# A change to a kernel

A Trainium2 kernel in raw Bass for eight cores. Each change is traced through the code before it is run; then its result is given, and at the end why.

## The inputs

From the reference program:

~~~python
kernel_name = 'mk_adj_preln_d2_adj_r2_8a7747'
~~~

The reference program's inputs, by name, type and shape, before any split over the cores:

~~~text
x: float32 [1354, 128]
adj: float32 [1354, 1354]
L0_gnn_weight: float32 [128, 128]
L0_gnn_bias: float32 [128]
L1_gnn_Wq: float32 [1024, 128]
L1_gnn_Wk: float32 [1024, 128]
L1_gnn_Wv: float32 [1024, 128]
L1_gnn_Wo: float32 [128, 1024]
~~~

## The kernel

This version passes the check below. Parts that the changes do not touch are left out, as marked.

~~~python
import struct
import concourse.bass as bass
from concourse import mybir
from contextlib import ExitStack
F32 = mybir.dt.float32
F16 = mybir.dt.float16
ALU = mybir.AluOpType
ACT = mybir.ActivationFunctionType
AX_X = mybir.AxisListType.X
N, D, H = 1354, 128, 8
P = 128
CORES = 8
C = D * H
HEADS = D // CORES
EXTRA = 96
TILES = -(-N // P)
# ... lines 17 to 19 left out
PADN = TILES * P
ROWPAD = TILES * ROWS
LEADROWS = 11
OUTROWS = 170
MINE = 182
HALF = MINE // 2
# ... lines 26 to 30 left out
Z = 4
ZW = D // Z
# ... lines 33 to 35 left out
MAX_NORM = 1.0 - 0.004
ARTANH_CLIP = 1.0 - 2.0 ** -23
ARTANH_MAX_NORM = 3.1063029
SCALE = float(D) ** -0.5
# ... lines 40 to 46 stand in the diff
ADDED_AT = EDGES[2] - ADDED
EXP_COLS = [(a, b - a) for a, b in zip(EDGES, EDGES[1:])]
SUMW = 339
SUM_COLS = [(c * SUMW, min(SUMW, N - c * SUMW)) for c in range(4)]
SLOTS = 3
LAST_BLOCK, EDGE = divmod(D + (HEADS - 1) * N, D)
LAST_COLS = [(max(0, g * SLOTS * D - EDGE), min(N, (g + 1) * SLOTS * D - EDGE)) for g in range(4)]
# ... lines 54 to 56 left out
VROW = H + 1
LEAD = 4
WARM_COLS = 4 * [BANK] + 5 * [2 * D] + 3 * [D] + 3 * [2 * D]
EXTRA_SUMS = ((0, 2), (2, 6), (6, TILES))
EXPS_AFTER = ((6,), (2, 5, 6))
# ... lines 62 to 68 stand in the diff
GROUPS = (0, P // 2)
SPLIT_ROWS = 4 * H
SCORE_ROWS = P // 2
MAX_ROWS = SCORE_ROWS - 1
# ... lines 73 to 75 left out
LAST_LAG = 2
QUIET = (HEADS - 1) * TILES - LEAD
OUT_ROWS = [HALF, LAST_BLOCK - HALF]
EARLY_ROWS = 64
# ... lines 80 to 90 stand in the diff
def stream_at(h):
    return LEADROWS * D + (h - 1) * N
def queries(h):
    return (0, N) if h else (N - EXTRA, EXTRA)
def order_of_maxima():
    order = [(h, s) for h in range(1, HEADS + 1) for s in range(TILES)]
# ... lines 97 to 101 left out
def parts_before(h):
    return len(EXTRA_TILES) + (h - 1) * 2 * TILES if h else 0
def lag_at(g):
    return max(LAST_LAG, LAG - max(0, g - QUIET + 1))
# ... lines 106 to 111 stand in the diff
    ctx = ExitStack()
    with ctx:
        def sb(name, shape, dt=F32):
# ... lines 115 to 117 left out
        def sem(name):
            return ctx.enter_context(nc.semaphore(name))
        q_split = nc.dram_tensor("q_split", (2 * H, STREAM), F16, kind="Internal").ap()
        k_split = nc.dram_tensor("k_split", (2 * H, STREAM), F16, kind="Internal").ap()
# ... lines 122 to 125 left out
        adj = adj_sb[:].rearrange("p (t n) -> p t n", t=TILES)
        ring = sb("ring", [P, TILES * N])
        probs = [ring[:, t * N:(t + 1) * N] for t in range(TILES)]
# ... lines 129 to 146 left out
        x_rows = sb("x_rows", [P, TILES, D])
# ... lines 148 to 164 left out
        block_t = sb("block_t", [P, Z, MINE])
        carry_sb = sb("carry_sb", [P, 2 * Z])
        v_stage = [sb(f"v_stage{k}", [P, D * VROW]) for k in range(2)]
        neg_adj_max = sb("neg_adj_max", [P, TILES])
        key_weight = sb("key_weight", [P, TILES])
        neg_row_top = sb("neg_row_top", [P, 1])
        neg_top = sb("neg_top", [P, 1])
# ... lines 172 to 178 stand in the diff
        wo_sb = sb("wo_sb", [P, H, D])
        earlier_sb = sb("earlier_sb", [P, 2])
        ident = sb("ident", [P, P])
        wpair_sb = sb("wpair_sb", [P, H, D // 2])
        diff = [sb(f"diff{b}", [P, LEAD_PAIRS]) for b in range(2)]
        q_ops = [sb(f"q_ops{b}", [P, PADN], F16) for b in range(3)]
        k_ops = [sb(f"k_ops{b}", [P, PADN], F16) for b in range(3)]
        pair_ops = [sb(f"pair_ops{b}", [P, LEAD_PAIRS], F16) for b in range(3)]
# ... lines 187 to 194 left out
        o_rows = [sb(f"o_rows{i}", [P, VROW, D]) for i in range(2)]
        recip_sum = sb("recip_sum", [P, 2, D])
        o_t = sb("o_t", [P, H, MINE])
        y_rows = mine_sup
        s_ps = ps("s_ps", [P, 4, BANK])
# ... lines 200 to 205 stand in the diff
        proj_bank = [t_ps[:, b, :] for b in range(3)] + [o_ps[:]] + [s_ps[:, b, :] for b in range(3)]
        dot_ps = o_ps[:, 0:TILES]
        adj_ps = s_ps[:, 3, :]
        x_loaded, w0_loaded, bias_loaded, w_loaded = sem("x_loaded"), sem("w0_loaded"), sem("bias_loaded"), sem("w_loaded")
        adj_loaded = [sem(f"adj_loaded{i}") for i in range(3)]
        adj_mine_loaded, mine_loaded, wo_loaded = sem("adj_mine_loaded"), sem("mine_loaded"), sem("wo_loaded")
        ident_set, pads_set, ones_set, o_pads_set = sem("ident_set"), sem("pads_set"), sem("ones_set"), sem("o_pads_set")
        stat_set, dve_step = sem("stat_set"), sem("dve_step")
        stat_ready, stat_done, scaled = sem("stat_ready"), sem("stat_done"), sem("scaled")
        rows_ready, rows_turned, rows_t_ready = sem("rows_ready"), sem("rows_turned"), sem("rows_t_ready")
        own_squared, mine_ready, mine_turned, kept_ready, blocks_ready = sem("own_squared"), sem("mine_ready"), sem("mine_turned"), sem("kept_ready"), sem("blocks_ready")
# ... lines 217 to 223 stand in the diff
        v_stored = [sem(f"v_stored{i}") for i in range(len(STORES))]
        ops_loaded = [sem(f"ops_loaded{b}") for b in range(3)]
        v_loaded = [sem(f"v_loaded{b}") for b in range(2)]
        neg_max_placed = [sem(f"neg_max_placed{b}") for b in range(2)]
        diff_ready, relu_ready = sem("diff_ready"), sem("relu_ready")
        singles_ready, singles_maxed = sem("singles_ready"), sem("singles_maxed")
        evens_ready, pairs_maxed = sem("evens_ready"), sem("pairs_maxed")
        neg_max_ready = sem("neg_max_ready")
        shifted_ready, exp_done = sem("shifted_ready"), sem("exp_done")
        first_ready, first_done = sem("first_ready"), sem("first_done")
# ... lines 234 to 240 stand in the diff
        PADS = 3 * 5 + 4
        def ops_of(h):
            return 8 * 16 * (h // 3 + 1)
# ... lines 244 to 247 left out
        def after_tile(h, i):
            ahead, s = h + 1 + (i + LEAD) // TILES, (i + LEAD) % TILES
            return (ahead, s) if ahead <= HEADS else None
        def pairs_of(m):
            return LEAD_PAIRS if m < len(FIRST_MAXIMA) else PAIRS
        def max_ps(m):
            first = m <= TILES
# ... lines 255 to 261 stand in the diff
        def tile_behind(h, i):
            g = (h - 1) * TILES + i + 1
            return (1 + g // TILES, g % TILES) if g < HEADS * TILES else None
        def pairs_beside(h, i):
            before = tile_before(h, i)
            return after_tile(*before) if before else FIRST_MAXIMA[-1]
        def quiet_before(h, i):
            return max(0, (h - 1) * TILES + i - QUIET)
        def placing(h, g):
            row = q_ops[h % 3][g + MAX_ROWS:g + SCORE_ROWS, :]
            return (row[:, 0:ROWS * TILES], neg_max[h % 2][0:ROWS, :]) if h else (row[:, 0:EXTRA], neg_max[0][0:EXTRA, 0:1])
        MAXIMA = order_of_maxima()
# ... lines 274 to 276 left out
        def _(sp):
            sp.dma_start(x_rows[:], x.rearrange("(p t) d -> p t d", t=TILES)).then_inc(x_loaded, 16)
            sp.dma_start(w0_sb[:, 0:D], w0_t).then_inc(w0_loaded, 16)
            sp.dma_start(bias_b[:], bias.to_broadcast([P, D])).then_inc(bias_loaded, 16)
            sp.dma_start(adj_mine_sb, adj_mine.rearrange("(p t) r -> p t r", t=TILES)).then_inc(adj_mine_loaded, 16)
            sp.dma_start(mine_x[0:HALF, :, :], x_mine.rearrange("(s p) d -> p s d", s=2)).then_inc(mine_loaded, 16)
            sp.dma_start(carry_sb[:], carry.to_broadcast([P, 2 * Z])).then_inc(mine_loaded, 16)
            sp.dma_start(wqk_sb, wqk.rearrange("p (w h j) -> p w h j", w=2, h=H)).then_inc(w_loaded, 16)
            sp.dma_start(wv_sb, wv).then_inc(w_loaded, 16)
            for i, (t0, t1) in enumerate(((0, 4), (4, 8), (8, TILES))):
                sp.dma_start(adj[:, t0:t1, :], adj_t.rearrange("(p t) n -> p t n", t=TILES)[:, t0:t1, :]).then_inc(adj_loaded[i], 16)
            sp.dma_start(wo_sb[:], wo.rearrange("p (h d) -> p h d", h=H)).then_inc(wo_loaded, 16)
            sp.dma_start(earlier_sb[:], earlier).then_inc(wo_loaded, 16)
            def load_keys(h, g):
                b, first = h % 3, stream_at(h)
                for r in (g, g + 2 * H):
                    sp.dma_start(k_ops[b][r:r + 2 * H, 0:N], k_split[:, first:first + N]).then_inc(ops_loaded[b], 16)
            def load_operands(h):
                b, first = h % 3, stream_at(h)
# ... lines 296 to 299 left out
                for g in GROUPS:
                    sp.dma_start(q_ops[b][g:g + SPLIT_ROWS, 0:n], q_src).then_inc(ops_loaded[b], 16)
# ... lines 302 to 306 left out
                for r in (0, 2 * H):
                    sp.dma_start(pair_ops[b][r:r + 2 * H, :], pair_split[:, first // 2:first // 2 + LEAD_PAIRS]).then_inc(ops_loaded[b], 16)
                load_keys(h, GROUPS[0])
            def load_v(h):
                b, first = h % 2, stream_at(h)
                src = v_rows[first:first + LASTROW, :].rearrange("(p t) c -> p (t c)", t=TILES)
                sp.dma_start(v_sb[b][0:FULL, :], src).then_inc(v_loaded[b], 16)
                sp.dma_start(v_sb[b][FULL:ROWS, 0:VROW], v_rows[first + LASTROW:first + N, :]).then_inc(v_loaded[b], 16)
# ... lines 315 to 358 left out
            for h in range(1, HEADS + 1):
                sp.wait_ge(shifted_ready, parts_before(h))
# ... lines 361 to 371 left out
                if h == HEADS - 2:
# ... lines 373 to 375 left out
                    sp.dma_start(o_rows[0][0:1, :, D - EXTRA:D], blocks[0:1, :, D - EXTRA:D]).then_inc(o_early, 16)
                    sp.dma_start(o_rows[0][1:HALF, :, :], blocks[1:HALF, :, :]).then_inc(o_early, 16)
                elif h == HEADS - 1:
                    for early in (HEADS - 3, HEADS - 2):
                        sp.wait_ge(sums_stored[early % 2], stored_of(early))
                    sp.dma_start(o_rows[1][0:LATE_BLOCK - HALF, :, :], blocks[HALF:LATE_BLOCK, :, :]).then_inc(o_loaded, 16)
                elif h == HEADS:
                    c0, w = SUM_COLS[3]
# ... lines 384 to 386 left out
                    sp.dma_start(o_rows[1][LATE_BLOCK - HALF:OUT_ROWS[1], :, :], blocks[LATE_BLOCK:LAST_BLOCK, :, :]).then_inc(o_loaded, 16)
            for n, (i, rows, _) in enumerate(Y_PARTS):
                first, last = (max(r, LEADROWS) if i == 0 else min(r, OUTROWS + LEADROWS - HALF) for r in (rows.start, rows.stop))
                at = i * HALF - LEADROWS
                sp.wait_ge(y_added, n + 1)
                sp.dma_start(out[at + first:at + last, :], y_rows[first:last, i, :]).then_inc(out_stored, 16)
            sp.wait_ge(out_stored, 16 * len(Y_PARTS))
        @block.gpsimd
        def _(pool):
            nc.gpsimd.memset(ident[:], 0.0).then_inc(ident_set, 1)
# ... lines 397 to 400 left out
            nc.gpsimd.memset(o_rows[0][:], 1.0).then_inc(o_pads_set, 1)
# ... lines 402 to 407 left out
            pads = [buf[:, N:PADN] for buf in k_ops] + [buf[:].bitcast(F32) for buf in q_ops + pair_ops] + [buf[:] for buf in v_sb + part_max]
            for part in pads:
                nc.gpsimd.memset(part, 0.0).then_inc(pads_set, 1)
            nc.gpsimd.memset(o_t[:], 0.0).then_inc(o_pads_set, 1)
            pool.wait_ge(xt_ready, len(ROW_BANKS))
            tt, ts = nc.gpsimd.tensor_tensor, nc.gpsimd.tensor_scalar
            A = slice(0, ROWS)
# ... lines 415 to 449 stand in the diff
            def weigh_v(h):
                pool.wait_ge(v_loaded[h % 2], 32 * (h // 2 + 1))
                rows = v_sb[h % 2][A, 0:TILES * VROW].rearrange("p (t c) -> p t c", c=VROW)
                tt(rows, rows, key_weight[A, :].unsqueeze(2).to_broadcast([ROWS, TILES, VROW]), ALU.mult).then_inc(v_weighted, 1)
            pool.wait_ge(key_weight_ready, 1)
            for h in range(2):
                weigh_v(h)
            for c, (t0, t1) in enumerate(EXTRA_TILES):
                pool.wait_ge(exp_done, c + 1)
                part = probs_extra[A, t0:t1, :]
                tt(part, part, adj[A, t0:t1, N - EXTRA:N], ALU.mult).then_inc(extra_probs, 1)
            for h in range(1, HEADS + 1):
# ... lines 462 to 468 stand in the diff
        M = slice(0, HALF)
        def st(name, n=TILES):
            return stat[A, at_stat[name], 0:n]
# ... lines 472 to 485 left out
        def _(act):
# ... lines 487 to 492 left out
            def load_table(func):
                act.wait_ge(ones_set, 3)
                if tables[0]:
                    act.wait_ge(table_loaded, tables[0])
                tables[0] += 1
# ... lines 498 to 504 stand in the diff
            exps = [0]
            def next_exp(parts=2):
                for _ in range(min(parts, 2 * TILES - exps[0])):
                    exp_part(exps[0] // 2, exps[0] % 2)
                    exps[0] += 1
            for b, t0, n in ROW_BANKS:
                act.wait_ge(rows_turned, b + 1)
                nc.scalar.activation(rows_t[:, t0:t0 + n, :], s_ps[:, b, 0:n * D].rearrange("p (t r) -> p t r", r=D)[:, :, 0:ROWS],
# ... lines 513 to 530 left out
            for i in range(n):
                nc.scalar.activation(xt[A, t0 + i, 0:D], t_ps[A, b, i * D:(i + 1) * D], ACT.Copy,
                                     scale=stat[A, at_stat["c1"], t0 + i:t0 + i + 1]).then_inc(xt_last, 1)
# ... lines 534 to 547 left out
            for z in range(1, Z):
                nc.scalar.activation(block_t[:, z, :].rearrange("p (s r) -> p s r", s=2),
                                     s_ps[:, 2, 0:2 * D].rearrange("p (s r) -> p s r", r=D)[:, :, 0:HALF], ACT.Relu,
                                     scale=carry_sb[:, Z + z:Z + z + 1]).then_inc(kept_ready, 1)
# ... lines 552 to 563 left out
            def relu_diff(h, s):
                m = TURN[h, s]
                act.wait_ge(diff_ready, m + 1)
                if m >= 2:
                    act.wait_ge(pairs_maxed, m - 1)
                nc.scalar.activation(diff[m % 2][:, 0:pairs_of(m)], max_ps(m)[0][0], ACT.Relu).then_inc(relu_ready, 1)
# ... lines 570 to 572 left out
                for c in range(7):
                    high_part(k, c)
                    if c in EXPS_AFTER[k]:
                        next_exp()
# ... lines 577 to 583 stand in the diff
                for i in range(2):
                    for p in range(2):
                        if LOW_AT[i][p] == k:
                            copy_turned(i, p)
            for u, (h, s) in enumerate(FIRST_MAXIMA):
                relu_diff(h, s)
                next_exp(2 if u < 2 else 1)
                if u == TILES + 2:
                    act.wait_ge(neg_top_ready, 1)
                    act.wait_ge(adj_max_ready, TILES)
                    nc.scalar.activation(key_weight[A, :], neg_adj_max[A, :], ACT.Exp, bias=neg_top[A], scale=-2.0).then_inc(key_weight_ready, 1)
                    for c, (t0, t1) in enumerate(EXTRA_TILES):
                        act.wait_ge(shifted_ready, c + 1)
                        nc.scalar.activation(probs_extra[A, t0:t1, :], t_ps[A, c, 0:(t1 - t0) * EXTRA].rearrange("p (t u) -> p t u", u=EXTRA),
                                             ACT.Exp, scale=SCALE).then_inc(exp_done, 1)
            for h in range(1, HEADS + 1):
                for i in range(TILES):
                    if h >= 2:
                        act.wait_ge(tile_summed, sums_before(h - 1) + i + 1)
                    elif i == TILES - 1:
                        act.wait_ge(tile_summed, 1)
                    if (h, i) == (1, LATE_TILE):
# ... lines 606 to 620 stand in the diff
                    copy_turned_at((h - 1) * TILES + i - QUIET)
            copy_turned_at(LAST_QUIET)
            act.wait_ge(tile_summed, sums_before(HEADS + 1))
# ... lines 624 to 626 left out
        def _(dve):
# ... lines 628 to 638 left out
            tt, ts, stt = nc.vector.tensor_tensor, nc.vector.tensor_scalar, nc.vector.scalar_tensor_tensor
            recip = nc.vector.reciprocal
# ... lines 641 to 647 left out
            for b, t0, n in ROW_BANKS:
                stt(out=centred[A, t0:t0 + n, :], in0=st("mean2")[:, t0:t0 + n].unsqueeze(2).to_broadcast([ROWS, n, D]), scalar=-0.5,
                    in1=x_rows[A, t0:t0 + n, :], op0=ALU.mult, op1=ALU.add).then_inc(rows_ready, 1)
# ... lines 651 to 731 left out
            for b, t0, n in ROW_BANKS[:-1]:
                tt(xt[A, t0:t0 + n, 0:D], t_ps[A, b, 0:n * D].rearrange("p (t d) -> p t d", d=D),
                   st("c1")[:, t0:t0 + n].unsqueeze(2).to_broadcast([ROWS, n, D]), ALU.mult).then_inc(xt_ready, 1)
            def adj_maximum(t):
                dve.wait_ge(adj_loaded[t // 4], 16)
                nc.vector.tensor_reduce(neg_adj_max[A, t:t + 1], adj[A, t, :], AX_X, ALU.max, negate=True).then_inc(adj_max_ready, 1)
# ... lines 738 to 747 left out
            for s in range(2):
                stt(out=mine_sup[M, s, :], in0=bias_b[M, :], scalar=own("w")[:, s:s + 1], in1=s_ps[M, s, 0:D],
                    op0=ALU.mult, op1=ALU.add).then_inc(sup_ready, 1)
# ... lines 751 to 780 left out
            for s in range(2):
                ts(mine_h[M, s, :], mine_x[M, s, :], own_mv[M, s, 0:1], own("r")[:, s:s + 1], ALU.subtract, ALU.mult).then_inc(mine_ready, 1)
            dve.wait_ge(mine_turned, 1)
            ts(block_t[:, 0, :].rearrange("p (s r) -> p s r", s=2),
               s_ps[:, 0, 0:2 * D].rearrange("p (s r) -> p s r", r=D)[:, :, 0:HALF], 0.0, None, ALU.max).then_inc(blocks_ready, 1)
            dve.wait_ge(blocks_ready, 1)
            for z in range(1, Z):
                dve.wait_ge(kept_ready, z)
                stt(out=block_t[:, z, 0:MINE - 1], in0=block_t[:, 0, 1:MINE], scalar=carry_sb[:, z:z + 1],
                    in1=block_t[:, z, 0:MINE - 1], op0=ALU.mult, op1=ALU.add).then_inc(blocks_ready, 1)
            def low_part(k, c):
                n = BLOCKS[k][1]
                dve.wait_ge(high_done, 7 * k + c + 1)
                part = stage[k][c // 2]
                tt(part[0:n, low_rows(c), :], bank_of(k, c)[0:n, :].rearrange("p (h j) -> p h j", j=D if c < 4 else D // 2),
                   part[0:n, high_rows(c), :], ALU.subtract).then_inc(low_done, 1)
# ... lines 797 to 802 left out
            def single_maximum(h, s):
                m = TURN[h, s]
                dve.wait_ge(singles_ready, m + 1)
                nc.vector.reduce_max(part_max[h % 2][:, s, 1:2], max_ps(m)[0][2], AX_X).then_inc(singles_maxed, 1)
            def pair_maximum(h, s):
                m = TURN[h, s]
                dve.wait_ge(evens_ready, m + 1)
                dve.wait_ge(relu_ready, m + 1)
                d = diff[m % 2][:, 0:pairs_of(m)]
                nc.vector.tensor_tensor_reduce(out=d, in0=max_ps(m)[0][1], in1=d, scale=1.0, scalar=LOWEST, op0=ALU.add, op1=ALU.max,
                                               accum_out=part_max[h % 2][:, s, 0:1]).then_inc(pairs_maxed, 1)
            def join_parts(h):
                b, n = h % 2, max_tiles(h)
                dve.wait_ge(singles_maxed, TURN[h, n - 1] + 1)
                dve.wait_ge(pairs_maxed, TURN[h, n - 1] + 1)
                if h >= 2:
                    dve.wait_ge(neg_max_placed[b], placed_of(h - 2))
# ... lines 820 to 827 stand in the diff
                tt(probs[t][A, c0:c0 + w], third_ps[(h * TILES + t) % 2][A, 0:w], adj[A, t, c0:c0 + w], ALU.mult).then_inc(vec_probs, 1)
            def copy_sums(h):
                dve.wait_ge(tile_summed, sums_before(h + 1))
                if h >= 1:
# ... lines 832 to 845 stand in the diff
                stt(out=o_t[:, heads, at:at + n], in0=turn_ps[:, heads, 0:n], scalar=earlier_sb[:, 0:1], in1=o_t[:, heads, at:at + n],
                    op0=ALU.mult, op1=ALU.add).then_inc(o_t_high, 1)
            def copy_turned_at(k):
                for i in range(2):
                    for p in range(2):
                        if HIGH_AT[i][p] == k:
                            copy_turned(i, p)
            def add_residual(n):
                dve.wait_ge(y_ready, n + 1)
                i, rows, y = Y_PARTS[n]
                tt(y_rows[rows, i, :], mine_x[rows, i, :], y[rows, :], ALU.add).then_inc(y_added, 1)
            for u, (h, s) in enumerate(FIRST_MAXIMA[:1 + TILES]):
# ... lines 858 to 860 left out
                if u == 1:
                    dve.wait_ge(adj_max_ready, TILES)
                    nc.vector.tensor_reduce(neg_row_top[A], neg_adj_max[A], AX_X, ALU.min).then_inc(row_top_ready, 1)
# ... lines 864 to 868 left out
                elif u == 8:
                    dve.wait_ge(top_spread, 1)
                    ts(neg_top[:], adj_ps[:, P:P + 1], 2.0, None, ALU.mult).then_inc(neg_top_ready, 1)
# ... lines 872 to 880 left out
            for h in range(1, HEADS + 1):
                for i in range(TILES):
                    ahead, pairs, before = after_tile(h, i), pairs_beside(h, i), tile_before(h, i)
                    if before:
                        third_product(*before)
                    if i == (LAG if h < HEADS else LAST_LAG) - 1:
                        copy_sums(h - 1)
                    if ahead:
                        single_maximum(*ahead)
                    if pairs:
# ... lines 891 to 904 stand in the diff
            add_residual(0)
            dve.wait_ge(last_turned, 1)
            turned = t_ps[:, 0, 0:SLOTS * P].rearrange("p (k g c) -> p c g k", k=SLOTS, g=4)
            link(ts(last_sum[:], turned[:, H, :, :], LEAST_SUM, None, ALU.max))
            link(recip(last_sum[:], last_sum[:]))
            at = LEADROWS + LAST_BLOCK
            link(tt(last_normed[:].rearrange("p h (g k) -> p h g k", k=SLOTS), turned[:, 0:H, :, :],
                    last_sum[:].unsqueeze(1).to_broadcast([P, H, 4, SLOTS]), ALU.mult))
            link(ts(o_t[:, :, at:at + 4 * SLOTS], last_normed[:], earlier_sb[:, 1:2], None, ALU.mult))
            part = o_t[:, :, at - 1:at - 1 + 4 * SLOTS]
            stt(out=part, in0=last_normed[:], scalar=earlier_sb[:, 0:1], in1=part, op0=ALU.mult, op1=ALU.add).then_inc(last_placed, 1)
# ... lines 916 to 918 left out
        def _(pe):
            mm = nc.tensor.matmul
# ... lines 921 to 965 left out
            pe.wait_ge(wpair_ready, 1)
            def project(k, c, z):
                r0, n = BLOCKS[k]
                bank = bank_of(k, c)[0:n, :]
                if c < 5:
                    width = D if c < 4 else D // 2
                    cols = slice(z * width // Z, (z + 1) * width // Z)
# ... lines 973 to 976 left out
            pe.wait_ge(blocks_ready, 1)
            for c in range(2):
                project(0, c, 0)
            for c in range(5):
                for z in range(1 if c < 2 else 0, Z):
                    if c == 0:
                        pe.wait_ge(blocks_ready, z + 1)
# ... lines 984 to 992 left out
            def max_queries(h, s, g):
                rows = slice(g, g + MAX_ROWS)
                return q_ops[h % 3][rows, s::TILES] if h else q_ops[0][rows, 0:P]
            def diff_scores(h, s):
# ... lines 997 to 1000 left out
                if m >= ago:
                    pe.wait_ge(relu_ready, m - ago + 1)
# ... lines 1003 to 1005 left out
                mm(diff_ps, max_queries(h, s, GROUPS[0]), pair_ops[h % 3][0:MAX_ROWS, 0:pairs_of(m)], start=True, stop=True).then_inc(diff_ready, 1)
            def single_scores(h, s):
                m = TURN[h, s]
                (_, _, single_ps), ago = max_ps(m)
                if m >= ago:
                    pe.wait_ge(singles_maxed, m - ago + 1)
                g = GROUPS[1]
                mm(single_ps, max_queries(h, s, g), k_ops[h % 3][g:g + MAX_ROWS, 2 * pairs_of(m):N], start=True, stop=True).then_inc(singles_ready, 1)
            def even_scores(h, s):
                m = TURN[h, s]
                (_, even_ps, _), ago = max_ps(m)
                if m >= ago:
                    pe.wait_ge(pairs_maxed, m - ago + 1)
                g = GROUPS[1]
                mm(even_ps, max_queries(h, s, g), k_ops[h % 3][g:g + MAX_ROWS, 0:2 * pairs_of(m):2], start=True, stop=True).then_inc(evens_ready, 1)
            def shifted_third(h, t, c):
                b = h % 2
# ... lines 1023 to 1030 stand in the diff
                    pe.wait_ge(vec_probs, weighed_before(h) + t - 1)
                c0, w = EXP_COLS[c]
# ... lines 1033 to 1040 stand in the diff
            def add_adjacency(h, t):
                if h == 1:
                    pe.wait_ge(ident_half_set, 1)
                    pe.wait_ge(adj_split, t + 1)
                c0, w = EXP_COLS[1]
                for part in range(2):
                    ins = mm(t_ps[:, 1, ADDED_AT - c0:w], ident_half[0:ROWS, :], adj_halves[0:ROWS, t, part * ADDED:(part + 1) * ADDED],
                             start=False, stop=part == 1)
                ins.then_inc(shifted_ready, 1)
            def weighted_sum(h, t):
                b = h % 2
                if t == 0:
# ... lines 1053 to 1060 stand in the diff
                    ins = mm(o_ps[32 * c:32 * c + VROW, at:at + w], v_sb[b][0:ROWS, t * VROW:(t + 1) * VROW],
                             probs[t][0:ROWS, c0:c0 + w], start=t == 0, stop=t == TILES - 1)
                ins.then_inc(tile_summed, 1)
            def extra_scores():
                pe.wait_ge(relu_ready, 1 + TILES)
                pe.wait_ge(singles_maxed, 1 + TILES)
                pe.wait_ge(pairs_maxed, 1 + TILES)
# ... lines 1068 to 1070 left out
                for c, (t0, t1) in enumerate(EXTRA_TILES):
                    for t in range(t0, t1):
                        ins = mm(t_ps[:, c, (t - t0) * EXTRA:(t - t0 + 1) * EXTRA], k_ops[0][0:SCORE_ROWS, t::TILES], q_ops[0][0:SCORE_ROWS, 0:EXTRA],
                                 start=True, stop=True)
                    ins.then_inc(shifted_ready, 1)
            def extra_sum(k):
                if k == 0:
                    pe.wait_ge(v_weighted, 1)
                t0, t1 = EXTRA_SUMS[k]
                pe.wait_ge(extra_probs, 1 + max(c for c, (first, _) in enumerate(EXTRA_TILES) if first < t1))
                for t in range(t0, t1):
                    ins = mm(o_ps[0:VROW, 0:EXTRA], v_sb[0][0:ROWS, t * VROW:(t + 1) * VROW], probs_extra[0:ROWS, t, :],
# ... lines 1083 to 1100 stand in the diff
                    weigh_output(0, [head for head in range(H) if WEIGH_AT[head] == k])
# ... lines 1102 to 1107 stand in the diff
                    ins = mm(y[rows, :], o_t[:, h, i * HALF + rows.start:i * HALF + rows.stop], wo_sb[:, h, :], start=h == 0, stop=h == H - 1)
                if h == H - 1:
                    ins.then_inc(y_ready, 1)
            pe.wait_ge(pads_set, PADS)
            for u, (h, s) in enumerate(FIRST_MAXIMA):
                diff_scores(h, s)
                single_scores(h, s)
                if u == len(FIRST_MAXIMA) - 1:
                    shifted_third(1, 0, 0)
# ... lines 1117 to 1123 left out
                if u == 3:
                    pe.wait_ge(row_top_ready, 1)
                    nc.tensor.transpose(adj_ps[0:1, 0:ROWS], neg_row_top[0:ROWS, :], ident[0:ROWS, 0:ROWS]).then_inc(top_turned, 1)
                elif u == 6:
                    pe.wait_ge(ones_set, 3)
                    pe.wait_ge(top_found, 1)
                    mm(adj_ps[:, P:P + 1], ones_row[:], top_one[:], start=True, stop=True).then_inc(top_spread, 1)
# ... lines 1131 to 1140 stand in the diff
                        diff_scores(*ahead)
                        single_scores(*ahead)
                    shifted_third(h, i, 2)
                    if pairs:
                        even_scores(*pairs)
# ... lines 1146 to 1152 stand in the diff
                    finish_sums(LAST_QUIET)
            pe.wait_ge(edge_placed, 16)
            mm(o_ps[0:VROW, 0:EDGE], ident[0:VROW, 0:VROW], o_edge[:], start=True, stop=True).then_inc(edge_added, 1)
            pe.wait_ge(exp_done, parts_before(HEADS + 1))
            weigh_output(1, range(0, TURN_HEADS))
            pe.wait_ge(sums_copied, HEADS + 1)
            for k in range(SLOTS):
                ins = nc.tensor.transpose(t_ps[:, 0, k * P:(k + 1) * P], o_last[:, k * P:(k + 1) * P], ident[:])
# ... lines 1161 to 1164 left out
def kernel(x, adj, L0_gnn_weight, L0_gnn_bias, L1_gnn_Wq, L1_gnn_Wk, L1_gnn_Wv, L1_gnn_Wo):
# ... lines 1166 to 1168 left out
    x, adj = np.asarray(x), np.asarray(adj)
# ... lines 1170 to 1203 left out
~~~

## The check

Each version is built for the chip and then run in the instruction-level simulator with its race detector on. The run must end, and the outputs must be finite and agree with the reference within bounds. A version can fail by a data race, a semaphore race, a deadlock, NaN or inf, wrong values, a read of memory that it has not written, or a refusal by the build. The simulator fills memory that was never written with NaN and refuses most reads of bytes that still belong to an earlier tile.

## Change 1, to the kernel above

~~~diff
--- before.py
+++ after.py
@@ -40,7 +40,6 @@
 BANK = 512
 PAIRS = 422
 LEAD_PAIRS = BANK
-POOLW_LAST = 420
 EDGES = (0, BANK, N - BANK, N)
 ADDED = 120
 LOWEST_ADDED = -60000.0
@@ -62,7 +61,6 @@
 MAXIMA_AFTER = ((4, 4), (1, 3, 4))
 EARLY_MAXIMA = 3
 EARLY_HALVES = 3
-EARLY_SHIFTS = -(-EARLY_HALVES // 2)
 EXTRA_TURN = 4
 LATE_TILE = 3
 V_TURN = 9
@@ -80,11 +78,10 @@
 NORM_HEADS = 2
 NORMS = H // NORM_HEADS
 LAST_QUIET = HEADS * TILES - QUIET
-RECIP_AT = (0, 9)
-NORM_AT = (1, 10)
-TURN_AT = (3, 12)
-LOW_AT = ((5, 7), (13, LAST_QUIET))
-HIGH_AT = ((6, 8), (14, LAST_QUIET))
+DIVISORS_AT = (1, 9)
+TURN_AT = (2, 10)
+LOW_AT = ((5, 6), (13, 14))
+HIGH_AT = ((6, 7), (14, LAST_QUIET))
 WEIGH_AT = (10, 11, 12, 13, 14, 14, LAST_QUIET, LAST_QUIET)
 TURN_HEADS = H // 2
 LATE_BLOCK = (D + (HEADS - 2) * N) // D
@@ -106,6 +103,9 @@
 def sums_beside(h, i):
     g = (h - 1) * TILES + i
     return [(1 + n // TILES, n % TILES) for n in range(max(0, g - lag_at(g - 1)), g - lag_at(g) + 1)]
+def normed_heads(p):
+    first = TURN_HEADS * (p % 2) + NORM_HEADS * (p // 2)
+    return slice(first, first + NORM_HEADS)
 def sums_before(h):
     return 1 + (h - 1) * TILES if h else 0
 def build_block(nc, x, x_mine, adj_t, adj_mine, w0_t, bias, carry, wqk, wv, wo, earlier, out):
@@ -172,7 +172,7 @@
         top_one = sb("top_one", [1, 1])
         ident_half = sb("ident_half", [P, P], F16)
         adj_score = [sb(f"adj_score{b}", [P, ADDED]) for b in range(2)]
-        adj_halves = adj[:, :, ADDED_AT:EDGES[2]].bitcast(F16)
+        adj_halves = x_rows[:].rearrange("p t d -> p (t d)")[:, 0:TILES * ADDED].bitcast(F16).rearrange("p (t a) -> p t a", a=2 * ADDED)
         adj_shift = sb("adj_shift", [P, TILES])
         table_scratch = sb("table_scratch", [1, 1])
         ones_row = sb("ones_row", [1, P])
@@ -200,6 +200,7 @@
         t_ps = ps("t_ps", [P, 3, BANK])
         o_ps = ps("o_ps", [P, BANK])
         turn_ps = s_ps[:, 0:2, :].rearrange("p b (h r) -> p (b h) r", r=D)
+        divisor_ps = s_ps[:, 2, D:2 * D]
         Y_PARTS = [(0, slice(0, HALF), s_ps[:, 2, 0:D]), (1, slice(0, EARLY_ROWS), t_ps[:, 1, 0:D]), (1, slice(EARLY_ROWS, HALF), s_ps[:, 3, 0:D])]
         pair_ps = t_ps[:, 0:2, :].rearrange("p b c -> p (b c)")
         third_ps = [t_ps[:, 2, :], s_ps[:, 3, :]]
@@ -217,7 +218,7 @@
         w0_ready, mx_ready, mx_squared, dots_ready = sem("w0_ready"), sem("mx_ready"), sem("mx_squared"), sem("dots_ready")
         xt_ready, xt_last, sup_ready, support_ready = sem("xt_ready"), sem("xt_last"), sem("sup_ready"), sem("support_ready")
         adj_max_ready, top_turned, top_found, top_spread, adj_shift_ready = sem("adj_max_ready"), sem("top_turned"), sem("top_found"), sem("top_spread"), sem("adj_shift_ready")
-        row_top_ready, neg_top_ready, v_weighted, key_weight_ready, ident_half_set, adj_scored, adj_high, adj_split, wpair_ready, table_loaded = sem("row_top_ready"), sem("neg_top_ready"), sem("v_weighted"), sem("key_weight_ready"), sem("ident_half_set"), sem("adj_scored"), sem("adj_high"), sem("adj_split"), sem("wpair_ready"), sem("table_loaded")
+        row_top_ready, neg_top_ready, v_weighted, key_weight_ready, ident_half_set, adj_scored, adj_clipped, adj_high, adj_split, wpair_ready, table_loaded = sem("row_top_ready"), sem("neg_top_ready"), sem("v_weighted"), sem("key_weight_ready"), sem("ident_half_set"), sem("adj_scored"), sem("adj_clipped"), sem("adj_high"), sem("adj_split"), sem("wpair_ready"), sem("table_loaded")
         e_ready = sem("e_ready")
         proj_done, high_done, low_done = sem("proj_done"), sem("high_done"), sem("low_done")
         qk_stored = [[sem(f"qk_stored{i}_{w}") for w in range(3)] for i in range(len(STORES))]
@@ -234,7 +235,7 @@
         vec_probs, side_probs, pool_probs, extra_probs = sem("vec_probs"), sem("side_probs"), sem("pool_probs"), sem("extra_probs")
         tile_summed, sums_copied = sem("tile_summed"), sem("sums_copied")
         sums_stored = [sem(f"sums_stored{b}") for b in range(2)]
-        o_early, o_loaded, recip_ready, normed = sem("o_early"), sem("o_loaded"), sem("recip_ready"), sem("normed")
+        o_early, o_loaded, divisors_turned, recip_ready, normed = sem("o_early"), sem("o_loaded"), sem("divisors_turned"), sem("recip_ready"), sem("normed")
         edge_placed, edge_added, last_turned, last_placed = sem("edge_placed"), sem("edge_added"), sem("last_turned"), sem("last_placed")
         o_turned, o_t_low, o_t_high, y_ready, y_added, out_stored = sem("o_turned"), sem("o_t_low"), sem("o_t_high"), sem("y_ready"), sem("y_added"), sem("out_stored")
         block = ctx.enter_context(nc.Block())
@@ -255,7 +256,7 @@
             n, a = pairs_of(m), t_ps if first and m % 2 else s_ps
             return (a[:, 0, 0:n], a[:, 1, 0:n], a[:, 2, 0:N - 2 * n]), 2 if first or m == TILES + 1 else 1
         def pool_queries(h, i):
-            return POOLW_LAST if (h, i) == (HEADS, TILES - 1) else ADDED_AT
+            return ADDED_AT if after_tile(h, i) else EDGES[1]
         def tile_before(h, i):
             g = (h - 1) * TILES + i - 1
             return (1 + g // TILES, g % TILES) if g >= 0 else None
@@ -415,35 +416,40 @@
             def shift_adj(t):
                 pool.wait_ge(adj_max_ready, t + 1)
                 ts(adj_shift[A, t:t + 1], neg_adj_max[A, t:t + 1], 2.0, 1.0, ALU.mult, ALU.mult).then_inc(adj_shift_ready, 1)
-            for t in range(EARLY_SHIFTS):
-                shift_adj(t)
-            pool.wait_ge(adj_shift_ready, EARLY_SHIFTS)
+            def score_adj(t):
+                pool.wait_ge(adj_loaded[t // 4], 16)
+                pool.wait_ge(adj_shift_ready, t + 1)
+                if t >= 2:
+                    pool.wait_ge(adj_split, t - 1)
+                ts(adj_score[t % 2][A, :], adj[A, t, ADDED_AT:EDGES[2]], neg_adj_max[A, t:t + 1], 2.0 / SCALE, ALU.add, ALU.mult).then_inc(adj_scored, 1)
+            def split_adj(t):
+                score, high, low = adj_score[t % 2][A, :], adj_halves[A, t, 0:ADDED], adj_halves[A, t, ADDED:2 * ADDED]
+                pool.wait_ge(adj_scored, t + 1)
+                ts(score, score, 0.0, LOWEST_ADDED, ALU.min, ALU.max).then_inc(adj_clipped, 1)
+                pool.wait_ge(adj_clipped, t + 1)
+                ts(high, score, 1.0, 1.0, ALU.mult, ALU.mult).then_inc(adj_high, 1)
+                pool.wait_ge(adj_high, t + 1)
+                tt(low, score, high, ALU.subtract).then_inc(adj_split, 1)
+            shift_adj(0)
+            score_adj(0)
+            shift_adj(1)
             pool.wait_ge(w_loaded, 32)
             nc.gpsimd.tensor_tensor(wpair_sb[:], wqk_sb[:, 1, :, 1::2], wqk_sb[:, 1, :, 0::2], ALU.subtract).then_inc(wpair_ready, 1)
             pool.wait_ge(wpair_ready, 1)
+            score_adj(1)
+            pool.wait_ge(adj_scored, 2)
             for i, g in enumerate(GROUPS):
                 pool.wait_ge(pads_set, len(pads) + 3 * i)
                 for buf in k_ops:
                     nc.gpsimd.memset(buf[g + SPLIT_ROWS:g + 2 * SPLIT_ROWS, 0:N].bitcast(F32), TWO_ONES).then_inc(pads_set, 1)
             pool.wait_ge(pads_set, PADS)
             ts(ident_half[:], ident[:], 1.0, 1.0, ALU.mult, ALU.mult).then_inc(ident_half_set, 1)
-            def split_adj(t):
-                pool.wait_ge(adj_loaded[t // 4], 16)
-                score, high, low = adj_score[t % 2][A, :], adj_halves[A, t, 0:ADDED], adj_halves[A, t, ADDED:2 * ADDED]
-                ts(score, adj[A, t, ADDED_AT:EDGES[2]], neg_adj_max[A, t:t + 1], 2.0 / SCALE, ALU.add, ALU.mult).then_inc(adj_scored, 1)
-                pool.wait_ge(adj_scored, 2 * t + 1)
-                ts(score, score, 0.0, LOWEST_ADDED, ALU.min, ALU.max).then_inc(adj_scored, 1)
-                pool.wait_ge(adj_scored, 2 * t + 2)
-                ts(high, score, 1.0, 1.0, ALU.mult, ALU.mult).then_inc(adj_high, 1)
-                pool.wait_ge(adj_high, t + 1)
-                tt(low, score, high, ALU.subtract).then_inc(adj_split, 1)
-            for t in range(EARLY_SHIFTS, TILES):
+            pool.wait_ge(blocks_ready, Z)
+            for t in range(2):
+                split_adj(t)
+            for t in range(2, TILES):
                 shift_adj(t)
-                if t == EARLY_MAXIMA:
-                    pool.wait_ge(blocks_ready, Z)
-                if t >= EARLY_MAXIMA:
-                    split_adj(t - EARLY_MAXIMA)
-            for t in range(TILES - EARLY_MAXIMA, TILES):
+                score_adj(t)
                 split_adj(t)
             pool.wait_ge(adj_split, TILES)
             pool.wait_ge(e_ready, TILES)
@@ -462,7 +468,10 @@
                 for t in range(TILES):
                     if t == V_TURN and h < HEADS:
                         weigh_v(h + 1)
-                    pool.wait_ge(exp_done, parts_before(h) + 2 * t + 1)
+                    if after_tile(h, t):
+                        pool.wait_ge(exp_done, parts_before(h) + 2 * t + 1)
+                    else:
+                        pool.wait_ge(first_done, quiet_before(h, t) + 1)
                     cols = slice(0, pool_queries(h, t))
                     tt(probs[t][A, cols], probs[t][A, cols], adj[A, t, cols], ALU.mult).then_inc(pool_probs, 1)
         A = slice(0, ROWS)
@@ -498,7 +507,9 @@
                 nc.scalar.activation(table_scratch[:], ones_row[0:1, 0:1], func).then_inc(table_loaded, 1)
             def exp_part(t, part):
                 act.wait_ge(adj_shift_ready, t + 1)
-                cols = (slice(0, ADDED_AT), slice(EDGES[2], N))[part]
+                if part:
+                    act.wait_ge(adj_scored, t + 1)
+                cols = (slice(0, ADDED_AT), slice(ADDED_AT, N))[part]
                 ins = nc.scalar.activation(adj[A, t, cols], adj[A, t, cols], ACT.Exp, bias=adj_shift[A, t:t + 1], scale=2.0)
                 if part:
                     ins.then_inc(e_ready, 1)
@@ -577,7 +588,7 @@
             def copy_turned(i, p):
                 act.wait_ge(o_pads_set, 2)
                 act.wait_ge(wo_loaded, 32)
-                act.wait_ge(o_turned, 2 * i + p + 1)
+                act.wait_ge(normed, NORMS * i + NORMS - 1 + p)
                 n, at, heads = OUT_ROWS[i], LEADROWS + i * HALF, slice(TURN_HEADS * p, TURN_HEADS * (p + 1))
                 nc.scalar.activation(o_t[:, heads, at:at + n], turn_ps[:, heads, 0:n], ACT.Copy, scale=earlier_sb[:, 1:2]).then_inc(o_t_low, 1)
             def copy_turned_at(k):
@@ -606,15 +617,16 @@
                         for stored in qk_stored:
                             for w in range(3):
                                 act.wait_ge(stored[w], 16)
-                    first = 0
-                    if not after_tile(h, i):
-                        first = EDGES[1]
+                    if after_tile(h, i):
+                        act.wait_ge(shifted_ready, parts_before(h) + 2 * i + 1)
+                        nc.scalar.activation(probs[i][A, 0:EDGES[2]], pair_ps[A, 0:EDGES[2]], ACT.Exp, scale=SCALE).then_inc(exp_done, 1)
+                        relu_diff(*after_tile(h, i))
+                    else:
                         act.wait_ge(first_ready, quiet_before(h, i) + 1)
-                        nc.scalar.activation(probs[i][A, 0:first], pair_ps[A, 0:first], ACT.Exp, scale=SCALE).then_inc(first_done, 1)
-                    act.wait_ge(shifted_ready, parts_before(h) + 2 * i + 1)
-                    nc.scalar.activation(probs[i][A, first:EDGES[2]], pair_ps[A, first:EDGES[2]], ACT.Exp, scale=SCALE).then_inc(exp_done, 1)
-                    if after_tile(h, i):
-                        relu_diff(*after_tile(h, i))
+                        nc.scalar.activation(probs[i][A, 0:EDGES[1]], pair_ps[A, 0:EDGES[1]], ACT.Exp, scale=SCALE).then_inc(first_done, 1)
+                        second = pair_ps[A, EDGES[1]:EDGES[2]]
+                        act.wait_ge(shifted_ready, parts_before(h) + 2 * i + 1)
+                        nc.scalar.activation(second, second, ACT.Exp, scale=SCALE).then_inc(exp_done, 1)
                     act.wait_ge(shifted_ready, parts_before(h) + 2 * i + 2)
                     third = third_ps[(h * TILES + i) % 2][A, 0:EXP_COLS[2][1]]
                     nc.scalar.activation(third, third, ACT.Exp, scale=SCALE).then_inc(exp_done, 1)
@@ -820,8 +832,8 @@
                 nc.vector.tensor_reduce(neg_max[b][:, 0:n], part_max[b][:, 0:n, :], AX_X, ALU.max, negate=True).then_inc(neg_max_ready, 1)
             def side_product(h, t):
                 dve.wait_ge(exp_done, parts_before(h) + 2 * t + 1)
-                cols = slice(POOLW_LAST, ADDED_AT)
-                tt(probs[t][A, cols], probs[t][A, cols], adj[A, t, cols], ALU.mult).then_inc(side_probs, 1)
+                cols = slice(EDGES[1], EDGES[2])
+                tt(probs[t][A, cols], pair_ps[A, cols], adj[A, t, cols], ALU.mult).then_inc(side_probs, 1)
             def third_product(h, t):
                 dve.wait_ge(exp_done, parts_before(h) + 2 * (t + 1))
                 c0, w = EXP_COLS[2]
@@ -832,14 +844,15 @@
                     dve.wait_ge(sums_stored[(h - 1) % 2], stored_of(h - 1))
                 nc.vector.tensor_copy(o_sb[:], o_ps[:, 0:SUMW]).then_inc(sums_copied, 1)
             def recip_sums(i):
-                dve.wait_ge(o_loaded if i else o_early, 32)
+                dve.wait_ge(divisors_turned, i + 1)
                 n = OUT_ROWS[i]
-                recip(recip_sum[0:n, i, :], o_rows[i][0:n, H, :]).then_inc(recip_ready, 1)
+                recip(recip_sum[:, i, 0:n], divisor_ps[:, 0:n]).then_inc(recip_ready, 1)
             def normalise(i, p):
                 dve.wait_ge(recip_ready, i + 1)
+                dve.wait_ge(o_turned, NORMS * i + p + 1)
                 n = OUT_ROWS[i]
-                part = o_rows[i][0:n, NORM_HEADS * p:NORM_HEADS * (p + 1), :]
-                tt(part, part, recip_sum[0:n, i, :].unsqueeze(1).to_broadcast([n, NORM_HEADS, D]), ALU.mult).then_inc(normed, 1)
+                part = turn_ps[:, normed_heads(p), 0:n]
+                tt(part, part, recip_sum[:, i, 0:n].unsqueeze(1).to_broadcast([P, NORM_HEADS, n]), ALU.mult).then_inc(normed, 1)
             def copy_turned(i, p):
                 dve.wait_ge(o_t_low, 2 * i + p + 1)
                 n, at, heads = OUT_ROWS[i], LEADROWS + i * HALF - 1, slice(TURN_HEADS * p, TURN_HEADS * (p + 1))
@@ -891,14 +904,14 @@
                         pair_maximum(*pairs)
                         if pairs[1] == TILES - 1:
                             join_parts(pairs[0])
-                    if (h, i) == (HEADS, TILES - 1):
+                    if not ahead:
                         side_product(h, i)
                     k = (h - 1) * TILES + i - QUIET
                     for half in range(2):
-                        if k == RECIP_AT[half]:
+                        if k == DIVISORS_AT[half]:
                             recip_sums(half)
-                        if 0 <= k - NORM_AT[half] < NORMS:
-                            normalise(half, k - NORM_AT[half])
+                        if 0 <= k - TURN_AT[half] < NORMS:
+                            normalise(half, k - TURN_AT[half])
                     copy_turned_at(k)
             third_product(HEADS, TILES - 1)
             copy_turned_at(LAST_QUIET)
@@ -1023,8 +1036,8 @@
                 if t == 0 and c == 0:
                     pe.wait_ge(neg_max_placed[b], placed_of(h))
                 quiet, before = after_tile(h, t) is None, tile_before(h, t)
-                if c == 0 and before and after_tile(*before) is None:
-                    pe.wait_ge(first_done, quiet_before(h, t))
+                if c < 2 and quiet_before(h, t):
+                    pe.wait_ge((first_done, side_probs)[c], quiet_before(h, t))
                 elif c == 0 or c == 1 and quiet:
                     pe.wait_ge(exp_done, parts_before(h) + 2 * t - 1 if before else len(EXTRA_TILES))
                 elif c == 2 and (h > 1 or t >= 2):
@@ -1033,8 +1046,8 @@
                 bank = third_ps[(h * TILES + t) % 2] if c == 2 else t_ps[:, c, :]
                 g = GROUPS[c == 1 or c == 2 and quiet]
                 rows = slice(g, g + SCORE_ROWS)
-                ins = mm(bank[:, 0:w], k_ops[h % 3][rows, t::TILES], q_ops[h % 3][rows, c0:c0 + w], start=True, stop=c != 1)
-                if c == 2:
+                ins = mm(bank[:, 0:w], k_ops[h % 3][rows, t::TILES], q_ops[h % 3][rows, c0:c0 + w], start=True, stop=c != 1 or quiet)
+                if c == 2 or c == 1 and quiet:
                     ins.then_inc(shifted_ready, 1)
                 elif c == 0 and quiet:
                     ins.then_inc(first_ready, 1)
@@ -1053,8 +1066,8 @@
                     pe.wait_ge(v_weighted, h + 1)
                     pe.wait_ge(sums_copied, h)
                 pe.wait_ge(vec_probs, weighed_before(h) + t + 1)
-                if (h, t) == (HEADS, TILES - 1):
-                    pe.wait_ge(side_probs, 1)
+                if after_tile(h, t) is None:
+                    pe.wait_ge(side_probs, quiet_before(h, t) + 1)
                 pe.wait_ge(pool_probs, (h - 1) * TILES + t + 1)
                 cols = [(c0, w, 0) for c0, w in SUM_COLS] if h < HEADS else [(c0, c1 - c0, 0 if c0 else EDGE) for c0, c1 in LAST_COLS]
                 for c, (c0, w, at) in enumerate(cols):
@@ -1083,18 +1096,31 @@
                              start=t == 0, stop=t == TILES - 1)
                 if t1 == TILES:
                     ins.then_inc(tile_summed, 1)
+            def turn_divisors(i):
+                pe.wait_ge(o_loaded if i else o_early, 32)
+                if i:
+                    pe.wait_ge(recip_ready, i)
+                else:
+                    pe.wait_ge(singles_maxed, len(MAXIMA))
+                n = OUT_ROWS[i]
+                nc.tensor.transpose(divisor_ps[:, 0:n], o_rows[i][0:n, H, :], ident[0:n, 0:n]).then_inc(divisors_turned, 1)
             def turn_sums(i, p):
-                pe.wait_ge(normed, NORMS * i + p + 1)
                 if i:
                     pe.wait_ge(o_t_low, 2 * i)
                     pe.wait_ge(o_t_high, 2 * i)
-                n, heads = OUT_ROWS[i], range(NORM_HEADS * p, NORM_HEADS * (p + 1))
-                for h in heads:
+                else:
+                    pe.wait_ge(relu_ready, len(MAXIMA))
+                    pe.wait_ge(pairs_maxed, len(MAXIMA))
+                if p >= 2:
+                    pe.wait_ge(normed, NORMS * i + p - 1)
+                n, heads = OUT_ROWS[i], normed_heads(p)
+                for h in range(heads.start, heads.stop):
                     ins = nc.tensor.transpose(turn_ps[:, h, 0:n], o_rows[i][0:n, h, :], ident[0:n, 0:n])
-                if heads.stop % TURN_HEADS == 0:
-                    ins.then_inc(o_turned, 1)
+                ins.then_inc(o_turned, 1)
             def finish_sums(k):
                 for half in range(2):
+                    if k == DIVISORS_AT[half]:
+                        turn_divisors(half)
                     if 0 <= k - TURN_AT[half] < NORMS:
                         turn_sums(half, k - TURN_AT[half])
                 if k in WEIGH_AT:
@@ -1102,6 +1128,8 @@
             def weigh_output(n, heads):
                 i, rows, y = Y_PARTS[n]
                 pe.wait_ge(wo_loaded, 32)
+                if n == 0:
+                    pe.wait_ge(recip_ready, 2)
                 pe.wait_ge(o_t_low, 2 * i + 1 + heads[-1] // TURN_HEADS)
                 pe.wait_ge(o_t_high, 2 * i + 1 + heads[-1] // TURN_HEADS)
                 for h in heads:
@@ -1131,10 +1159,13 @@
             for h in range(1, HEADS + 1):
                 for i in range(TILES):
                     ahead, pairs = after_tile(h, i), pairs_beside(h, i)
-                    add_adjacency(h, i)
-                    finish_sums((h - 1) * TILES + i - QUIET)
+                    if ahead:
+                        add_adjacency(h, i)
                     for tile in sums_beside(h, i):
                         weighted_sum(*tile)
+                    if not ahead:
+                        shifted_third(h, i, 1)
+                    finish_sums((h - 1) * TILES + i - QUIET)
                     if h == 1 and 1 <= i <= len(EXTRA_SUMS):
                         extra_sum(i - 1)
                     if ahead:
@@ -1146,7 +1177,8 @@
                     following = tile_behind(h, i)
                     if following:
                         shifted_third(*following, 0)
-                        shifted_third(*following, 1)
+                        if after_tile(*following):
+                            shifted_third(*following, 1)
             for t in range(TILES - LAST_LAG, TILES):
                 weighted_sum(HEADS, t)
                 if t == TILES - 2:
~~~

### Trace

1. Diff inventory.
   - Constants: POOLW_LAST and EARLY_SHIFTS go. DIVISORS_AT=(1,9), TURN_AT=(2,10), LOW_AT=((5,6),(13,14)), HIGH_AT=((6,7),(14,15)).
   - `normed_heads` is new. `adj_halves` moves from `adj` into `x_rows`. `divisor_ps` is s_ps bank 2, columns 128:256.
   - Semaphores adj_clipped and divisors_turned are added.
   - `pool_queries` gives 722 or, in quiet tiles, 512.
   - Pool: shift, score and split are reordered; quiet tiles wait on first_done.
   - ACT: exp part 1 covers 722:1354; the quiet middle part is exponentiated in place in PSUM; `copy_turned` waits on normed.
   - DVE: `side_product` runs in every quiet tile on 512:842; recip and normalise run after the transposes.
   - PE: a quiet c=1 score increments shifted_ready itself; `turn_divisors` is new; finish_sums comes after the weighted sums.

2. Numbers. TILES=11, EDGES=(0,512,842,1354), ADDED_AT=722, QUIET=161, LAST_QUIET=15. With g=(h-1)*11+i and k=g-161, `after_tile` is None exactly for g=161..175, so k=0..14. NORMS=4, and OUT_ROWS=[91, 68] since divmod(20438,128)=(159,86).

3. `adj_halves` shape: x_rows has 11*128=1408 fp32 per partition, and 11*120=1320 are used. As F16 that is 2640=11*240, which fits. Could the Pool overwrite x_rows while it is still needed? The printed reader is the DVE `stt` that forms `centred`. The Pool waits `blocks_ready, Z` before `split_adj(0)`, and the DVE issues those increments later on its strict FIFO. Any other reader in left-out lines cannot be judged.

4. Pool score buffers. score(0) and score(1) use buffers 0 and 1, and `adj_scored` reaches 2. split(0) waits for 1, clips, waits adj_clipped 1, writes high, waits adj_high 1, writes low. score(2) reuses buffer 0 after adj_split>=1; score(10) waits for 9. Each reuse is covered.

5. Can ACT exponentiate columns 722:842 before the Pool reads them raw? Part 1 now has `act.wait_ge(adj_scored, t + 1)`, and adj_scored counts one per tile. Part 0 stops at 722, which the score never reads. The DVE maximum is ordered through adj_shift_ready.

6. Does delaying shift(2) past `blocks_ready` make a cycle? EARLY_HALVES=3 means tiles 0 (both parts) and 1 (part 0), needing two shifts and one score, all placed before the blocks wait. The calls in EXPS_AFTER follow projections that need the blocks. The call after k=0,c=6 needs shift 3, for which three early maxima exist. At k=1, c=2, 5 and 6 need maxima 4, 5 and 6; the DVE places two after c=4 of k=0 and one after c=1 of k=1. No cycle appears. The exact site of the early halves is left out.

7. Coverage of probabilities. In quiet tiles the Pool multiplies 0:512, DVE side 512:842, DVE third 842:1354. In other tiles the Pool does 0:722, the split scores added by PE cover 722:842, and third covers the rest. `adj[...,722:842]` now holds exp values, as the quiet multiply needs. Tiles before 161 still receive `add_adjacency`, into bank columns 210:330. That is consistent.

8. shifted_ready counts. For a quiet tile, c=1 increments, then c=2, giving +2i+1 and +2i+2. At the end of g=160 PE issues only c=0 of g=161; c=1 comes in iteration 161 ahead of c=2. The group is closed by `stop=c != 1 or quiet`. ACT's waits match.

9. PSUM reuse, t_ps bank 1. At g=161, quiet_before=0, so c=1 waits exp_done of tile 160's middle part. At g=162 it waits side_probs>=1, and at g=175 side_probs>=14. Each is the DVE read of the preceding tile. Bank 0 waits first_done similarly. ACT's in-place exponential touches only bank 1, and DVE reads it after exp_done, so no conflict arises.

10. After the last tile, does `weigh_output(1, ...)` write bank 1 while side_product(16,10) reads it? PE names exp_done there. However, the preceding `weighted_sum(HEADS, 10)` waits `side_probs, quiet_before(h, t) + 1` = 15. That closes it.

11. The probs slot written by side_product: the old tile g-11 must be summed. ACT waited tile_summed before its exponential, and side waits that exponential's exp_done, so the order carries over. The operands are one PSUM and one SBUF input, which is legal.

12. Divisors, half 0. At k=1 PE waits o_early 32 and all singles_maxed, whose last DVE read of s_ps bank 2 is at g=160. The transpose [91,128] to [128,91] uses a 91x91 identity. DVE recip at k=1 waits divisors_turned 1; PE reached that point needing only side_probs 1, from DVE k=0. Half 1 at k=9 waits recip_ready 1 and o_loaded. That load depends on copy_sums(15) at g=166 (k=5); its middle lines are left out.

13. turn_ps has heads 0-3 in s_ps bank 0 and 4-7 in bank 1. `normed_heads` gives 0-1, 4-5, 2-3, 6-7. PE p=2 rewrites bank 0 only after normed>=1; p=3 rewrites bank 1 after normed>=2. PE p=1 works on bank 1 while DVE normalises bank 0. For half 1, p=2 waits 5 and p=3 waits 6. First use waits all relu_ready and pairs_maxed; the last pair maximum is at k=0. Half 1 waits o_t_low and o_t_high 2.

14. ACT copy. p=0 waits normed 3 (parts 0 and 2, bank 0), p=1 waits 4; half 1 waits 7 and 8. They run at k=5, 6, 13, 14, each after the DVE part of the iteration before. DVE high copies at 6, 7, 14, 15 wait o_t_low 1, 2, 3, 4. At k=6 ACT is on bank 1 and DVE on bank 0. No wait points forward.

15. s_ps bank 2 holds both divisors and the output product of part 0. Could the second transpose clear a running accumulation? turn_divisors(1) is at k=9, and the first weigh_output(0) at k=10 waits recip_ready 2. The group therefore opens afterwards and is not cut.

16. Moved PE order. weighted_sum(n) with n<=g-2 in the last head needs vec, side and pool products from earlier iterations. DVE copy_sums(15) at g=166 waits tile 164, summed by PE at g=166 before c=1. PE's c=1 there waits side(165), already done. No cycle appears.

17. Values. The recip is [D, n], broadcast over two heads, and matches the transposed layout. What the transposes read keeps the memset 1.0 or is loaded. VectorE writes fp32 into PSUM, which the Trainium skill's PSUM page allows.

18. Weighing. No fault was found in the printed lines. The riskiest new access is DVE's read of t_ps bank 1 in side_product, closed by the side_probs waits in shifted_third and weighted_sum. Next is the x_rows reuse, closed by the blocks_ready wait. What remains is in left-out lines. The forecast is that the version passes.

Verdict before the run: it passes the check (chance of passing: 86 in 100).

### Result

The version passed the check. It also gave the right result on a Trainium2 chip.

## Why change 1 passed

A near version failed with a data race:

~~~text
PsumBankConflict: PSUM bank conflict (core 0): PE WRITE(s_ps) and the earlier DVE WRITE(s_ps) both use PSUM bank 0, partitions 0-31, and nothing orders them: the earlier instruction is DVE instruction #886 and engine PE is only synchronized with DVE instructions through #885.
Prior Instruction I-4221 : DVE TensorTensor wait:S[o_turned]>=1 out=[dt.float32@s_ps_set:[[2048, 128], [128, 2], [1, 91]]] in=[dt.float32@s_ps_set:[[2048, 128], [128, 2], [1, 91]], dt.float32@recip_sum_set:[[256, 128], [0, 2], [1, 91]]] op=AluOpType.mult  update:S[normed]++1
[cut]
~~~

From that version to this one (the hunks that bear on the fault; 2 others are left out):

~~~diff
--- before.py
+++ after.py
@@ -104,4 +104,7 @@
     g = (h - 1) * TILES + i
     return [(1 + n // TILES, n % TILES) for n in range(max(0, g - lag_at(g - 1)), g - lag_at(g) + 1)]
+def normed_heads(p):
+    first = TURN_HEADS * (p % 2) + NORM_HEADS * (p // 2)
+    return slice(first, first + NORM_HEADS)
 def sums_before(h):
     return 1 + (h - 1) * TILES if h else 0
@@ -586,5 +589,5 @@
                 act.wait_ge(o_pads_set, 2)
                 act.wait_ge(wo_loaded, 32)
-                act.wait_ge(normed, NORMS * i + 2 * (p + 1))
+                act.wait_ge(normed, NORMS * i + NORMS - 1 + p)
                 n, at, heads = OUT_ROWS[i], LEADROWS + i * HALF, slice(TURN_HEADS * p, TURN_HEADS * (p + 1))
                 nc.scalar.activation(o_t[:, heads, at:at + n], turn_ps[:, heads, 0:n], ACT.Copy, scale=earlier_sb[:, 1:2]).then_inc(o_t_low, 1)
@@ -849,5 +852,5 @@
                 dve.wait_ge(o_turned, NORMS * i + p + 1)
                 n = OUT_ROWS[i]
-                part = turn_ps[:, NORM_HEADS * p:NORM_HEADS * (p + 1), 0:n]
+                part = turn_ps[:, normed_heads(p), 0:n]
                 tt(part, part, recip_sum[:, i, 0:n].unsqueeze(1).to_broadcast([P, NORM_HEADS, n]), ALU.mult).then_inc(normed, 1)
             def copy_turned(i, p):
@@ -1109,6 +1112,8 @@
                     pe.wait_ge(relu_ready, len(MAXIMA))
                     pe.wait_ge(pairs_maxed, len(MAXIMA))
-                n = OUT_ROWS[i]
-                for h in range(NORM_HEADS * p, NORM_HEADS * (p + 1)):
+                if p >= 2:
+                    pe.wait_ge(normed, NORMS * i + p - 1)
+                n, heads = OUT_ROWS[i], normed_heads(p)
+                for h in range(heads.start, heads.stop):
                     ins = nc.tensor.transpose(turn_ps[:, h, 0:n], o_rows[i][0:n, h, :], ident[0:n, 0:n])
                 ins.then_inc(o_turned, 1)
~~~

The easiest place to break is `turn_ps`, whose heads 0-3 lie in s_ps bank 0 and 4-7 in bank 1. DVE normalises one pair in place there while PE transposes the next.

The near version took heads `NORM_HEADS * p` onward, so pairs 0-1 and 2-3 shared bank 0, and `turn_sums` had no wait on `normed`. Its message names DVE #886, which waits `S[o_turned]>=1`: the first pair's normalise. PE was synchronised only through #885. The message is cut before the PE instruction, but the next write to bank 0 in PE's order is the transpose of heads 2-3: the quiet scores go to t_ps or s_ps bank 3, and no more maxima are scored. Different columns do not help: the PSUM page of the Trainium skill forbids two engines on one bank and quadrant at once.

Here `first = TURN_HEADS * (p % 2) + NORM_HEADS * (p // 2)` gives heads 0-1, 4-5, 2-3, 6-7, so adjacent turns use different banks. On returning to a bank, `pe.wait_ge(normed, NORMS * i + p - 1)` waits for 1 and 2 in half 0, and 5 and 6 in half 1. Bank 0 is finished by parts 0 and 2, hence ACT's `NORMS * i + NORMS - 1 + p`: 3, 4, then 7, 8. The first turns of half 1 wait for `o_t_low` and `o_t_high` to reach 2.

The trace in hindsight. The forecast was right. Step 13 decided it, with step 14 for the copies: bank alternation, and `normed` 1 and 2 in half 0, 5 and 6 in half 1.

Step 12 is too narrow in "needing only side_probs 1". The same step names `o_early` 32 and `singles_maxed`, and any weighted sum in that iteration adds vec_probs and pool_probs. Its conclusion holds, since the DVE counts among these come from DVE work placed before the k=1 reciprocal.

Step 18 ranked `side_product` as riskiest; the near run failed in `turn_ps`, which step 13 had closed.

Step 16's placing of tile 164 at g=166 rests on LAG, which is not printed. Steps 3, 6 and 12 left the other x_rows readers, the early-halves site and the middle loads open; the passing run shows no fault there in the simulator, and the chip run gave the right result.

To carry over. When a change makes VectorE update PSUM in place between PE transposes, map each step's heads to banks and check that every PE write is ordered after the last VectorE update in its own bank. Alternating banks only postpones that wait.
